# A change to a kernel

A Trainium2 kernel in raw Bass. Each change is traced through the code before it is run; then its result is given, and at the end why.

## The inputs

From the reference program:

~~~python
kernel_name = 'mk_adj_resnorm_d4_adj_r2_c4c572'
~~~

The reference program's inputs, by name, type and shape:

~~~text
x: float32 [2048, 256]
adj: float32 [2048, 2048]
L0_gnn_W: float32 [256, 256]
L0_gnn_b: float32 [256]
L1_gnn_weight: float32 [256, 256]
L1_gnn_bias: float32 [256]
L1_gnn_node_w: float32 [256, 1]
L1_gnn_edge_w: float32 [256, 256]
L2_gnn_W_sa: float32 [256, 256]
L2_gnn_a_sa: float32 [1, 512]
L2_gnn_W_gcnb: float32 [256, 256]
L2_gnn_b_gcnb: float32 [256]
L2_gnn_Wa: float32 [1, 512]
L2_gnn_ba: float32 [1]
L2_gnn_Wb: float32 [1, 512]
L2_gnn_bb: float32 [1]
L3_gnn_W: float32 [256, 256]
L3_gnn_b: float32 [256]
~~~

## The kernel

This version passes the check below. Parts that the changes do not touch are left out, as marked.

~~~python
from contextlib import ExitStack
import concourse.bass as bass
from concourse import mybir
F32 = mybir.dt.float32
F32R = mybir.dt.float32r
ACT = mybir.ActivationFunctionType
ALU = mybir.AluOpType
AX_X = mybir.AxisListType.X
RMAX = bass.bass_isa.ReduceOp.max
RADD = bass.bass_isa.ReduceOp.add
P = 128
N = 2048
D = 256
NT = N // P
DK = D // P
CW = 512
NC = N // CW
TC = CW // P
UJ = 4
NU = NT // UJ
HJ = 2
NH = NT // HJ
SLOTS0 = 4
HS = 4
# ... lines 25 to 28 left out
class Steps:
# ... lines 30 to 34 left out
    def wait(self):
        self.engine.wait_ge(self.semaphore, self.base + self.count)
    def restart(self, base):
        self.base, self.count = base, 0
def flat(ap):
    return ap.rearrange("p o d -> p (o d)")
def one(t):
    return bass.ds(t, 1)
# ... lines 43 to 79 left out
def graph_kernel(nc, T):
    with ExitStack() as ctx:
        def sb(stack, name, shape, dt=F32):
            return stack.enter_context(nc.sbuf_tensor(name, shape, dt))
        def sem(name):
            return ctx.enter_context(nc.semaphore(name))
        X = sb(ctx, "X", [P, NT, D])
# ... lines 87 to 100 left out
        PS = ctx.enter_context(nc.psum_tensor("PS", [P, 8, CW], F32))
        flat_ring = ring[:, :, :].rearrange("p a b -> p (a b)")
# ... lines 103 to 107 left out
        made = sem("const_made")
        gw_loaded, avec_made, wlr_out, gw_made = sem("gw_loaded"), sem("avec_made"), sem("wlr_out"), sem("gw_made")
        dve_steps = sem("dve_steps")
        steps = Steps(nc.vector, dve_steps)
        def load_all(sp, plan, loaded):
            for dst, src in plan:
                sp.dma_start(dst, src, allow_slow_non_contiguous=True).then_inc(loaded, 16)
        def weight(name):
            return T[name].rearrange("(k p) n -> p k n", p=P)
        def wait_apart(eng, semaphore, value):
            if not isinstance(value, int):
                value = eng.snap(value)
                eng.compute_val(value)
            eng.wait_ge(made, 4)
            eng.wait_ge(semaphore, value)
        def split_unit(v, src, q, features_split):
            t = slice(UJ * q, UJ * q + UJ)
            steps(v.tensor_copy(UH[:, t, :], src[:, t, :]))
            steps.wait()
            v.tensor_tensor(UL[:, t, :], src[:, t, :], UH[:, t, :].bitcast(F32),
                            ALU.subtract).then_inc(features_split, 1)
        def tile_product(pe, jt, mh, ml, bank):
            last = None
            for k in range(DK):
                fc = slice(k * P, k * P + P)
                for n, (u, m) in enumerate(((UH, mh), (UH, ml), (UL, mh))):
                    last = pe.matmul(PS[:, bank + k, :], u[:, jt, fc], m,
                                     start=(jt == 0 and n == 0), stop=(jt == NT - 1 and n == 2))
            return last
        def half_unit(pe, h, mh, ml, bank):
# ... lines 138 to 148 stand in the diff
                steps(v.bn_stats(stats[:, j, :], flat(X[:, one(t), :])))
            wait_apart(v, steps.semaphore, steps.base + steps.count)
            for j in range(len(tiles)):
                steps(v.bn_aggr(mv[:, j, :], stats[:, j, :]))
            steps.wait()
            n = len(tiles)
            v.tensor_scalar(rstd[:, 0:n], mv[:, 0:n, 1], EPS_LN, None, ALU.add).then_inc(var_ready, 1)
# ... lines 156 to 158 left out
        def normalise(v, tiles, index, roots_ready, normed):
            v.wait_ge(roots_ready, index + 1)
            for j, t in enumerate(tiles):
                Xt = flat(X[:, one(t), :])
                v.tensor_scalar(Xt, Xt, mv[:, j, 0:1], rstd[:, j:j + 1],
                                ALU.subtract, ALU.mult).then_inc(normed, 1)
        def chunk_tiles(c):
            return [c * TC + j for j in range(TC)]
        normed0 = sem("normed_0")
        with ExitStack() as lay:
# ... lines 169 to 171 left out
            TT = sb(lay, "TT0", [P, 2, CW])
# ... lines 173 to 271 left out
        def _(act):
# ... lines 273 to 283 left out
            def high(n):
# ... lines 285 to 299 left out
        def _(pe):
            pe.wait_ge(gw_loaded, 32)
            pe.wait_ge(avec_made, 2 * DK)
            for h in range(2):
                for k in range(DK):
                    last = pe.matmul(PS[:, 7, h * D:h * D + D], avec[:, (2 * h + k) * P:(2 * h + k) * P + P],
                                     WsaT[:, k, :], start=(k == 0), stop=(k == DK - 1))
            last.then_inc(wlr_out, 1)
            def degrees(c):
# ... lines 309 to 313 left out
                for j in range(TC):
                    last = pe.matmul(PS[:, 7, j:j + 1], TT[:, 0, j * P:j * P + P], ones[:, 0:1],
                                     start=True, stop=True)
                last.then_inc(deg_out, 1)
            def transform(c):
# ... lines 319 to 321 left out
                for k in range(DK):
                    for j in range(TC):
                        last = pe.transpose(PS[:, transpose_bank(c, k), j * P:j * P + P],
# ... lines 325 to 327 left out
                for p in range(2):
                    for j in range(2):
                        for k in range(DK):
                            last = pe.matmul(PS[:, xw_bank(c, p), j * D:j * D + D],
# ... lines 332 to 334 left out
            def product(n):
# ... lines 336 to 344 left out
                for i in range(TC):
                    cols = slice(i * P, i * P + P)
                    for k, (m, u) in enumerate(((MH, UH), (MH, UL), (ML, UH))):
                        last = pe.matmul(PS[:, 2 * c + i // 2, (i % 2) * D:(i % 2) * D + D],
# ... lines 349 to 365 left out
        def _(v):
# ... lines 367 to 390 left out
            def low(n):
# ... lines 392 to 420 left out
            for n in range(len(products0)):
# ... lines 422 to 431 left out
                low(n)
                for c in range(NC - 1):
                    if AHEAD <= n - last_tile[c] < AHEAD + TC:
                        take_rows(c, n - last_tile[c] - AHEAD)
                    if n == last_tile[c] + AHEAD + TC:
# ... lines 437 to 454 stand in the diff
            WH = sb(lay, "WH", [P, NT, P], F32R)
            WL = sb(lay, "WL", [P, NT, P], F32R)
            SH = sb(lay, "SH", [P, 2, DK, P], F32R)
            SL = sb(lay, "SL", [P, 2, DK, P], F32R)
            row_dots = sb(lay, "row_dots", [P, 4, D])
            logit = sb(lay, "logit", [P, NT])
            natt = sb(lay, "natt", [P, NT])
            small1 = sb(lay, "small1", [P, 8])
            mx = sb(lay, "mx", [P, 2, NC])
            nmax = sb(lay, "nmax", [P, 2])
            Z = sb(lay, "Z", [P, 2])
# ... lines 466 to 472 stand in the diff
        logit_exp, logit_sum = sem("logit_exp"), sem("logit_sum")
# ... lines 474 to 479 left out
        rows_read1 = sem("rows_read_1")
        var1, roots1, multiplied = sem("var_1"), sem("roots_1"), sem("multiplied")
        jobs = []
        for some in (range(NC - 1), range(NC - 1, NC)):
# ... lines 484 to 501 stand in the diff
            sp.wait_ge(low0, last_tile[0] + 1)
            sp.wait_ge(deg_odd, 2 * ADDS)
            def load(t, s):
                if later(t, 2):
                    sp.wait_ge(weighted, t - 1)
                sp.dma_start(arow[:, s, :], adj_rows[one(t), :, :].rearrange("o p n -> (o p) n"))\
                  .then_inc(arow_loaded[s], 16)
            load(0, 0)
# ... lines 510 to 516 stand in the diff
                load(g * 2, 0)
# ... lines 518 to 529 stand in the diff
                    for j in range(TC):
# ... lines 531 to 547 stand in the diff
                    pe.wait_ge(staged, t + 1)
                if later(t, 1):
                    pe.wait_ge(masked, (t - 1) * NC + c + 1)
                cols = slice(c * CW, c * CW + CW)
                for k in range(DK):
                    for n, (a, b) in enumerate(((SH, HH), (SH, HL), (SL, HH))):
                        last = pe.matmul(PS[:, c, :], a[:, s, k, :], b[:, k, cols],
                                         start=(k == 0 and n == 0), stop=(k == DK - 1 and n == 2))
                last.then_inc(scored, 1)
            def turn(t, s, g):
# ... lines 558 to 562 left out
                for r in range(UJ):
                    jt = UJ * g + r
                    last = pe.transpose(PS[:, 4 + g % 2, r * P:r * P + P],
                                        S[:, s, jt * P:jt * P + P], ident[:, :])
                last.then_inc(turned, 1)
            def weigh(t, s):
                if later(t, 2):
                    pe.wait_ge(rows_read1, t - 1)
                for g in range(NU):
                    pe.wait_ge(turned_low, t * NU + g + 1)
                    for r in range(UJ):
                        jt = UJ * g + r
                        for n, (w, u) in enumerate(((WH, UH), (WH, UL), (WL, UH))):
                            last = pe.matmul(PS[:, 6 + s, 0:D], w[:, jt, :], u[:, jt, :],
                                             start=(jt == 0 and n == 0),
                                             stop=(jt == NT - 1 and n == 2))
                last.then_inc(summed, 1)
            def tile(t, s):
                score(t, s, 0)
                score(t, s, 1)
                turn(t - 1, 1 - s, 0)
                score(t, s, 2)
                turn(t - 1, 1 - s, 1)
                score(t, s, 3)
                turn(t - 1, 1 - s, 2)
# ... lines 588 to 594 stand in the diff
            tile(2, 0)
# ... lines 596 to 601 left out
            for g in range(NU):
                turn(NT - 1, 1, g)
            weigh(NT - 1, 1)
        def sum_dots(act, t):
            wait_apart(act, multiplied, t * 4 + 4)
            for g in range(4):
                act.activation(row_dots[:, g, :], row_dots[:, g, :], ACT.Copy,
                               accum_out=flat(dots[:, one(t), g:g + 1])).then_inc(dots_taken, 1)
        @parts.scalar
        def _(act):
            for n, job in enumerate(jobs):
                act.wait_ge(job_done, n + 1)
                act.activation(job_target(job)[0], PS[:, n % BANKS1, :], ACT.Copy).then_inc(job_act, 1)
            act.wait_ge(logit_gmax, 1)
            act.activation(natt[:, :], logit[:, :], ACT.Exp, bias=small1[:, 2:3],
                           accum_out=small1[:, 3:4]).then_inc(logit_exp, 1)
# ... lines 618 to 621 left out
            def high(t, s):
                for g in range(NU):
                    act.wait_ge(turned, t * NU + g + 1)
                    act.activation(WH[:, UJ * g:UJ * g + UJ, :].rearrange("p t i -> p (t i)"),
                                   PS[:, 4 + g % 2, :], ACT.Copy).then_inc(turned_high, 1)
# ... lines 627 to 637 left out
            with act.Fori(2, NT // 2 - 1) as g:
                for s in (1, 0):
                    high(g * 2 + 1 - s, 1 - s)
                    exponent(g * 2 + 2 - s, s)
                    sum_dots(act, g * 2 - 1 - s)
            high(NT - 2, 0)
# ... lines 644 to 647 left out
            copy_left(act, 0)
# ... lines 649 to 654 stand in the diff
            pool.partition_all_reduce(small1[:, 4:5], small1[:, 3:4], P, RADD).then_inc(logit_sum, 1)
# ... lines 656 to 659 left out
            def multiply(t):
# ... lines 661 to 663 left out
                for g in range(4):
                    pool.tensor_tensor(row_dots[:, g, :], flat(X[:, one(t), :]), GW[:, g, :],
                                       ALU.mult).then_inc(multiplied, 1)
# ... lines 667 to 679 left out
            low_half(pool, 0, 2, raw_half(2))
# ... lines 681 to 708 stand in the diff
                cols = bass.ds(t * P, P)
                steps(v.tensor_scalar(SH[:, s, :, :], HH[:, :, cols].bitcast(F32), 1.0, None, ALU.mult))
                v.tensor_scalar(SL[:, s, :, :], HL[:, :, cols].bitcast(F32), 1.0, None,
                                ALU.mult).then_inc(staged, 1)
            def mask_bias(t, s, turns):
                v.wait_ge(arow_loaded[s], turns * 16 + 16)
                steps(v.tensor_scalar(bias_m[:, :], arow[:, s, :], 0.0, NEG_BIG, ALU.is_le, ALU.mult))
            def mask(t, s, c):
                cols = slice(c * CW, c * CW + CW)
                wait_apart(v, scored, t * NC + c + 1)
                v.tensor_tensor_reduce(S[:, s, cols], PS[:, c, :], bias_m[:, cols], 1.0, -3.0e38,
                                       ALU.add, ALU.max, mx[:, s, c:c + 1]).then_inc(masked, 1)
            def row_max(t, s):
                v.wait_ge(masked, t * NC + NC)
                v.tensor_reduce(nmax[:, s:s + 1], mx[:, s, :], AX_X, ALU.max,
                                negate=True).then_inc(max_ready, 1)
            def low(t, s, g):
                v.wait_ge(turned_high, t * NU + g + 1)
                w = slice(UJ * g, UJ * g + UJ)
                v.tensor_tensor(WL[:, w, :].rearrange("p t i -> p (t i)"), PS[:, 4 + g % 2, :],
                                WH[:, w, :].rearrange("p t i -> p (t i)").bitcast(F32),
                                ALU.subtract).then_inc(turned_low, 1)
# ... lines 731 to 748 left out
            def normalise_tile(t, s):
                v.wait_ge(roots1, t + 1)
                Xt = flat(X[:, one(t), :])
                v.tensor_scalar(Xt, Xt, mv[:, s, 0:1], rstd[:, s:s + 1],
                                ALU.subtract, ALU.mult).then_inc(normed1, 1)
            TILE_STEPS = 6
            def tile(t, s, half):
# ... lines 756 to 758 left out
                mask(t, s, 1)
                low(t - 1, 1 - s, 0)
                mask(t, s, 2)
                low(t - 1, 1 - s, 1)
                mask(t, s, 3)
                row_max(t, s)
                low(t - 1, 1 - s, 2)
                low(t - 1, 1 - s, 3)
# ... lines 767 to 770 left out
                take_rows(t - 1, 1 - s)
# ... lines 772 to 786 stand in the diff
            steps.wait()
# ... lines 788 to 802 left out
            for g in range(NU):
                low(NT - 1, 1, g)
            normalise_tile(NT - 2, 0)
            mask_half(v, 0, 0)
# ... lines 807 to 821 stand in the diff
            MH2 = sb(lay, "MH2", [P, HS, HJ, CW], F32R)
# ... lines 823 to 847 stand in the diff
        nsr_made, diag_made, left_out, left_copied = sem("nsr_made"), sem("diag_made"), sem("left_out"), sem("left_copied")
# ... lines 849 to 851 left out
        att_high, att_low = sem("att_high"), sem("att_low")
        z_half, z_added = sem("z_half"), sem("z_added")
        adj_done, att_done = sem("adj_done"), sem("att_done")
        copied_a, copied_e = sem("copied_a"), sem("copied_e")
        rows_out2, rows_read2 = sem("rows_out_2"), sem("rows_read_2")
# ... lines 857 to 859 left out
        rows_out3, rows_read3, normed3, stored = sem("rows_out_3"), sem("rows_read_3"), sem("normed_3"), sem("stored")
        var3, roots3 = sem("var_3"), sem("roots_3")
        C3 = NC
        N_W2 = 16 * 9
# ... lines 864 to 876 stand in the diff
                    sp.wait_ge(weighted, NT - 1 + q)
# ... lines 878 to 880 left out
                sp.dma_start(ring[:, UJ * (q % 2):UJ * (q % 2) + UJ, :], adj_units[q, :, :, bass.ds(c * CW, CW)])\
                  .then_inc(unit_loaded[q % 2], 16)
            load(0, 0)
# ... lines 884 to 891 stand in the diff
                for q in range(NU):
                    load(c, q)
            def load3(c, q):
                if isinstance(c, int):
                    last = (NC - 1) * NH + 2 * (q + 2) + 2 if q < 2 else NC * NH
                    sp.wait_ge(att_masked, last)
                    if q < 2:
                        sp.wait_ge(half_low, last)
                else:
# ... lines 901 to 906 stand in the diff
                for q in range(NU):
                    load3(c, q)
            for c in range(NC):
                sp.wait_ge(normed3, TC * (c + 1))
                t = slice(TC * c, TC * c + TC)
                sp.dma_start(out_rows[:, t, :], X[:, t, :]).then_inc(stored, 16)
            sp.wait_ge(stored, 16 * NC)
        def low_half(eng, c, h, raw):
            eng.wait_ge(half_high, c * NH + h + 1)
            eng.tensor_tensor(ML2[:, h % HS, :, :], raw, MH2[:, h % HS, :, :].bitcast(F32),
                              ALU.subtract).then_inc(half_low, 1)
        @parts.gpsimd
        def _(pool):
            def low(c, h):
                low_half(pool, c, h, raw_half(h))
            def add_z(c, h):
                s = h % 2
                if h:
                    pool.wait_ge(z_added, c * NH + h)
                elif later(c, 1):
                    pool.wait_ge(z_added, c * NH)
# ... lines 928 to 970 left out
        def split_low(v, q, high, features):
            v.wait_ge(high, q + 1)
            t = slice(UJ * q, UJ * q + UJ)
            v.tensor_tensor(UL[:, t, :], X[:, t, :], UH[:, t, :].bitcast(F32), ALU.subtract).then_inc(features, 1)
# ... lines 975 to 987 left out
        def copy_left(act, c):
            act.wait_ge(left_out, c + 1)
            act.activation(sleft[:, c * CW:c * CW + CW], PS[:, 2 + c % 2, :], ACT.Copy).then_inc(left_copied, 1)
        @parts.scalar
        def _(act):
            def high(c, h):
                high_half(act, c, h)
            def copy_a(c):
                act.wait_ge(adj_done, c * NH + NH)
# ... lines 997 to 1009 stand in the diff
            def tanh_mix(c):
                act.wait_ge(mix_in, c + 1)
                act.activation(RA[:, :, :], RA[:, :, :], ACT.Tanh, scale=0.5).then_inc(mix_tanh, 1)
            exponents(act, 0, 0)
            sum_dots(act, NT - 3)
            act.wait_ge(summed, NT)
            split_high(act, 0, normed1, high2)
            split_high(act, 1, normed1, high2)
            high(0, 2)
            exponents(act, 0, 1)
            high(0, 3)
# ... lines 1021 to 1053 left out
            def high3_half(c, h):
                act.wait_ge(unit3_loaded[h // 2], c * 16 + 16)
                act.wait_ge(adj_done, c * NH + NC * NH + h - HS + 1)
# ... lines 1057 to 1073 left out
            def copy_a3(c):
                wait_apart(act, adj_done, c * NH + NC * NH + NH)
                if isinstance(c, int) and c == 0:
                    act.wait_ge(rows_out2, NC * TC)
# ... lines 1078 to 1084 stand in the diff
                copy_a3(c - 1)
                for h in range(3, NH):
# ... lines 1087 to 1091 left out
        def left_rows(pe, c):
# ... lines 1093 to 1095 left out
            pe.matmul(PS[:, 2 + c % 2, :], ones[:, :], diag[:, c % 2, :],
                      start=True, stop=True).then_inc(left_out, 1)
        @parts.tensor
        def _(pe):
            def adj(c, h):
                pe.wait_ge(half_low, c * NH + h + 1)
# ... lines 1102 to 1108 stand in the diff
                if h == 0:
# ... lines 1110 to 1126 stand in the diff
                adj(c, 6)
                att(c, 4)
# ... lines 1129 to 1139 left out
            for h in range(4, NH):
                att(0, h - 4)
# ... lines 1142 to 1148 stand in the diff
                adj(c, 2)
                rows(c - 1, 0)
# ... lines 1151 to 1166 left out
            def adj3(c, h):
# ... lines 1168 to 1170 left out
                for r in range(HJ):
                    jt = HJ * h + r
                    for k in range(DK):
                        fc = slice(k * P, k * P + P)
                        for n, (u, m) in enumerate(((UH, MH2), (UH, ML2), (UL, MH2))):
                            last = pe.matmul(flat(PS[:, one(c * 2 + k), :]), u[:, jt, fc], m[:, h % HS, r, :],
                                             start=(jt == 0 and n == 0), stop=(jt == NT - 1 and n == 2))
# ... lines 1178 to 1193 stand in the diff
                rows3(c - 1, 0)
                rows3(c - 1, 1)
# ... lines 1196 to 1202 left out
        def right_scores(v, q):
            t = slice(UJ * q, UJ * q + UJ)
            v.wait_ge(dots_taken, 4 * UJ * (q + 1))
            v.tensor_scalar(nsr[:, t], dots[:, t, 1], -1.0, None, ALU.mult).then_inc(nsr_made, 1)
            v.tensor_scalar(nsr01[:, t], dots[:, t, 1], -0.01, None, ALU.mult).then_inc(nsr_made, 1)
        def left_diagonals(v, c):
            if c >= 2:
                v.wait_ge(left_out, c - 1)
            for j in range(TC):
                v.tensor_scalar(diag[:, c % 2, j * P:j * P + P], ident[:, :],
                                dots[:, c * TC + j, 0:1], None, ALU.mult).then_inc(diag_made, 1)
        def mask_half(v, c, h):
# ... lines 1215 to 1220 left out
            if later(u, 2):
                v.wait_ge(z_added, u - 1)
                v.wait_ge(att_low, u - 1)
            v.scalar_tensor_tensor(out=EM[:, s, :, :].rearrange("p r w -> p (r w)"),
                                   in0=raw_half(h).rearrange("p r w -> p (r w)"),
                                   scalar=0.0, in1=Eb.rearrange("p r w -> p (r w)"),
                                   op0=ALU.not_equal, op1=ALU.mult).then_inc(att_masked, 1)
        def split_half(v, c, h):
# ... lines 1229 to 1231 left out
            if later(u, HS):
                v.wait_ge(att_done, u - HS + 1)
            v.tensor_copy(EH[:, h % HS, :, :], EM[:, s, :, :]).then_inc(att_high, 1)
            v.wait_ge(att_high, u + 1)
            v.tensor_tensor(EL[:, h % HS, :, :], EM[:, s, :, :], EH[:, h % HS, :, :].bitcast(F32),
                            ALU.subtract).then_inc(att_low, 1)
        @parts.vector
        def _(v):
# ... lines 1240 to 1245 stand in the diff
                steps(v.tensor_copy(gate[:, j, :], PS[:, 4 + j % 2, D:D + 2]))
                v.tensor_copy(RE[:, j, :], PS[:, 6 + j % 2, 0:D + 1]).then_inc(rows_read2, 1)
            def add_gates(c):
                steps.wait()
                v.tensor_tensor(gate[:, :, :], gate[:, :, :], dots[:, bass.ds(c * TC, TC), 2:4],
                                ALU.add).then_inc(gates_in, 1)
            def mix_rows(c):
                v.wait_ge(rows_read2, 2 * TC * (c + 1))
                steps(v.tensor_scalar(zr[:, :], RE[:, :, D], EPS_ATT, None, ALU.add))
                steps.wait()
                steps(v.reciprocal(zr[:, :], zr[:, :]))
                v.wait_ge(gates_tanh, c + 1)
                steps(v.tensor_scalar(gate[:, :, :], gate[:, :, :], 0.5, 0.5, ALU.mult, ALU.add))
                steps.wait()
                steps(v.tensor_tensor(zr[:, :], zr[:, :], gate[:, :, 0], ALU.mult))
                steps.wait()
                for j in range(TC):
                    steps(v.tensor_scalar(RE[:, j, 0:D], RE[:, j, 0:D], zr[:, j:j + 1], None, ALU.mult))
                steps.wait()
# ... lines 1265 to 1269 left out
            def take_rows(c):
                v.wait_ge(mix_tanh, c + 1)
                steps(v.tensor_scalar(RA[:, :, :], RA[:, :, :], 0.5, 0.5, ALU.mult, ALU.add))
                steps.wait()
# ... lines 1274 to 1276 left out
            def add_bias3(q):
                if q == 0:
                    v.wait_ge(w3_loaded, 32)
                v.wait_ge(features3, q + 1)
                for t in range(UJ * q, UJ * q + UJ):
                    steps(v.scalar_tensor_tensor(out=X[:, t, :], in0=bias3[:, :], scalar=deg[:, t:t + 1],
                                                 in1=X[:, t, :], op0=ALU.mult, op1=ALU.add))
# ... lines 1284 to 1291 left out
            attention(0, 2)
            split_low(v, 3, high2, features2)
            right_scores(v, 3)
            left_diagonals(v, 3)
# ... lines 1296 to 1301 stand in the diff
            steps.wait()
# ... lines 1303 to 1310 stand in the diff
                        attention(c, 4 + j)
                add_gates(c - 1)
                mix_rows(c - 1)
                attention(c, 7)
                take_rows(c - 1)
                assert steps.count == PER_CHUNK
# ... lines 1317 to 1322 stand in the diff
            copy_rows(NC - 1, 2)
            copy_rows(NC - 1, 3)
            add_gates(NC - 1)
            split_low(v, 1, high3, features3)
            split_low(v, 2, high3, features3)
            mix_rows(NC - 1)
# ... lines 1329 to 1338 stand in the diff
                v.wait_ge(rows_out3, c * TC + j + 1)
                Xt = flat(X[:, one(c * TC + j), :])
                v.tensor_tensor(Xt, flat(PS[:, one(c * 2 + j % 2), 0:D]), Xt, ALU.add).then_inc(rows_read3, 1)
            def row_variances3(c):
                wait_apart(v, rows_read3, c * TC + TC)
                variances(v, chunk_tiles(c), var3)
# ... lines 1345 to 1351 stand in the diff
                low3(c, 6)
                take_rows3(c - 1, 2)
                take_rows3(c - 1, 3)
                row_variances3(c - 1)
                assert steps.count == 2 * TC
                low3(c, 7)
# ... lines 1358 to 1363 stand in the diff
            normalise(v, chunk_tiles(NC - 1), NC - 1, roots3, normed3)
        parts.run(nc)
def kernel(x, adj, L0_gnn_W, L0_gnn_b, L1_gnn_weight, L1_gnn_bias, L1_gnn_node_w, L1_gnn_edge_w,
# ... lines 1367 to 1371 left out
    arrays = {
        "x": x, "adj": adj, "adjT": np.transpose(adj), "W0T": np.transpose(L0_gnn_W), "b0": L0_gnn_b,
        "weight": L1_gnn_weight, "b1": L1_gnn_bias, "node_w": L1_gnn_node_w, "edge_w": L1_gnn_edge_w,
        "W_sa": L2_gnn_W_sa, "W_saT": np.transpose(L2_gnn_W_sa), "a_sa": L2_gnn_a_sa,
        "W_gcnb": L2_gnn_W_gcnb, "b_gcnb": L2_gnn_b_gcnb, "Wa": L2_gnn_Wa, "ba": L2_gnn_ba,
# ... lines 1377 to 1380 left out
    T = {name: nc.dram_tensor(name, a.shape, mybir.dt.from_np(a.dtype), kind="ExternalInput").ap()
         for name, a in arrays.items()}
    T["out"] = nc.dram_tensor("out", (N, D), F32, kind="ExternalOutput").ap()
# ... lines 1384 to 1386 left out
~~~

## The check

Each version is built for the chip and then run in the instruction-level simulator with its race detector on. The run must end, and the outputs must be finite and agree with the reference within bounds. A version can fail by a data race, a semaphore race, a deadlock, NaN or inf, wrong values, a read of memory that it has not written, or a refusal by the build. The simulator fills memory that was never written with NaN and refuses most reads of bytes that still belong to an earlier tile.

## Change 1, to the kernel above

~~~diff
--- before.py
+++ after.py
@@ -138,11 +138,16 @@
             for r in range(HJ):
                 last = tile_product(pe, HJ * h + r, mh[:, r, :], ml[:, r, :], bank)
             return last
-        def small_product(pe, bank, TT, W, j, width=D):
+        def small_product(pe, out, TH, TL, WH, WL, j):
             for k in range(DK):
-                last = pe.matmul(PS[:, bank, 0:width], TT[:, k, j * P:j * P + P], W[:, k, :],
-                                 start=(k == 0), stop=(k == DK - 1))
+                for n, (t, w) in enumerate(((TH, WH), (TH, WL), (TL, WH))):
+                    last = pe.matmul(out, t[:, k, j * P:j * P + P], w[:, k, :],
+                                     start=(k == 0 and n == 0), stop=(k == DK - 1 and n == 2))
             return last
+        def split_weights(v, raw, high, low, made):
+            steps(v.tensor_copy(high, raw))
+            steps.wait()
+            v.tensor_tensor(low, raw, high.bitcast(F32), ALU.subtract).then_inc(made, 1)
         def variances(v, tiles, var_ready):
             wait_apart(v, steps.semaphore, steps.base + steps.count)
             for j, t in enumerate(tiles):
@@ -437,18 +442,26 @@
                         row_variances(c)
                     if n == last_tile[c] + AHEAD + TC + 2:
                         normalise(v, chunk_tiles(c), c, roots0, normed0)
+            v.wait_ge(w1_loaded, 64)
+            split_weights(v, Wedge_raw, EdgeH[:, :, :], EdgeL[:, :, :], w1_split)
+            split_weights(v, Wsup_raw, SupH[:, :, :], SupL[:, :, :], w1_split)
             for j in range(TC):
                 take_rows(NC - 1, j)
             row_variances(NC - 1)
+            for n in range(3):
+                job_low(v, n)
             normalise(v, chunk_tiles(NC - 1), NC - 1, roots0, normed0)
         normed1, dots_taken = sem("normed_1"), sem("dots_taken")
         summed, weighted = sem("summed"), sem("weighted")
         with ExitStack() as lay:
-            Wedge = sb(lay, "Wedge", [P, DK, D])
-            Wsup = sb(lay, "Wsup", [P, DK, D])
+            EdgeH = sb(lay, "EdgeH", [P, DK, D], F32R)
+            EdgeL = sb(lay, "EdgeL", [P, DK, D], F32R)
+            SupH = sb(lay, "SupH", [P, DK, D], F32R)
+            SupL = sb(lay, "SupL", [P, DK, D], F32R)
             nodew = sb(lay, "nodew", [P, D])
             bias1 = sb(lay, "bias1", [P, D])
-            XT = sb(lay, "XT", [P, DK, N])
+            XTH = sb(lay, "XTH", [P, DK, N], F32R)
+            XTL = sb(lay, "XTL", [P, DK, N], F32R)
             HH = sb(lay, "HH", [P, DK, N], F32R)
             HL = sb(lay, "HL", [P, DK, N], F32R)
             bias_m = sb(lay, "bias_m", [P, N])
@@ -466,7 +479,9 @@
             scale1 = sb(lay, "scale1", [P, 2])
         arow = flat_ring[:, 0:2 * N].rearrange("p (s n) -> p s n", s=2)
         S = flat_ring[:, 2 * N:4 * N].rearrange("p (s n) -> p s n", s=2)
-        w1_loaded = sem("w1_loaded")
+        Wedge_raw, Wsup_raw = (flat_ring[:, (2 * N + i * DK * D):(2 * N + (i + 1) * DK * D)].rearrange(
+            "p (k d) -> p k d", k=DK) for i in range(2))
+        w1_loaded, w1_split, bias_added1 = sem("w1_loaded"), sem("w1_split"), sem("bias_added_1")
         arow_loaded = [sem(f"arow_loaded{i}") for i in range(2)]
         job_done, job_act, job_dve = sem("job_done"), sem("job_act"), sem("job_dve")
         logits_ready, logit_max, logit_gmax = sem("logits_ready"), sem("logit_max"), sem("logit_gmax")
@@ -484,18 +499,21 @@
             for kind in ("turn", "edge"):
                 jobs += [(kind, c, k) for c in some for k in range(DK)]
             jobs += [("support", t, 0) for c in some for t in range(c * TC, c * TC + TC, 2)]
-        split_count = [sum(j[0] != "turn" for j in jobs[:n + 1]) for n in range(len(jobs))]
         turns_done = {c: max(n for n, j in enumerate(jobs) if j[:2] == ("turn", c)) + 1 for c in range(NC)}
         BANKS1 = 6
         def job_target(job):
             kind, i, k = job
             cols = slice(i * CW, i * CW + CW)
             if kind == "turn":
-                return XT[:, k, cols], None
+                return XTH[:, k, cols], XTL[:, k, cols]
             if kind == "edge":
                 return HH[:, k, cols], HL[:, k, cols]
             return (UH[:, i:i + 2, :].rearrange("p t d -> p (t d)"),
                     UL[:, i:i + 2, :].rearrange("p t d -> p (t d)"))
+        def job_low(v, n):
+            hi, lo = job_target(jobs[n])
+            v.wait_ge(job_act, n + 1)
+            v.tensor_tensor(lo, PS[:, n % BANKS1, :], hi.bitcast(F32), ALU.subtract).then_inc(job_dve, 1)
         @parts.sync
         def _(sp):
             sp.wait_ge(high0, last_tile[0] + 1)
@@ -510,7 +528,7 @@
             load(1, 1)
             sp.wait_ge(high0, last_tile[1] + 1)
             sp.wait_ge(low0, last_tile[1] + 1)
-            load_all(sp, [(Wedge[:, :, :], weight("edge_w")), (Wsup[:, :, :], weight("weight")),
+            load_all(sp, [(Wedge_raw, weight("edge_w")), (Wsup_raw, weight("weight")),
                           (nodew[:, :], T["node_w"].rearrange("d o -> (d o)").partition_broadcast(P)),
                           (bias1[:, :], T["b1"].partition_broadcast(P))], w1_loaded)
             with sp.Fori(1, NT // 2) as g:
@@ -518,12 +536,10 @@
                 load(g * 2 + 1, 1)
         @parts.tensor
         def _(pe):
-            pe.wait_ge(w1_loaded, 64)
             for n, (kind, i, k) in enumerate(jobs):
                 if n >= BANKS1:
                     pe.wait_ge(job_act, n - BANKS1 + 1)
-                    if split_count[n - BANKS1]:
-                        pe.wait_ge(job_dve, split_count[n - BANKS1])
+                    pe.wait_ge(job_dve, n - BANKS1 + 1)
                 bank = PS[:, n % BANKS1, :]
                 if kind == "turn":
                     pe.wait_ge(normed0, TC * i + TC)
@@ -531,17 +547,16 @@
                         last = pe.transpose(bank[:, j * P:j * P + P],
                                             X[:, i * TC + j, k * P:k * P + P], ident[:, :])
                 elif kind == "edge":
-                    pe.wait_ge(job_act, turns_done[i])
+                    pe.wait_ge(w1_split, 2)
+                    pe.wait_ge(job_dve, turns_done[i])
+                    cols = slice(i * CW, i * CW + CW)
                     for kk in range(DK):
-                        last = pe.matmul(bank, Wedge[:, kk, k * P:k * P + P],
-                                         XT[:, kk, i * CW:i * CW + CW],
-                                         start=(kk == 0), stop=(kk == DK - 1))
+                        for m, (w, x) in enumerate(((EdgeH, XTH), (EdgeH, XTL), (EdgeL, XTH))):
+                            last = pe.matmul(bank, w[:, kk, k * P:k * P + P], x[:, kk, cols],
+                                             start=(kk == 0 and m == 0), stop=(kk == DK - 1 and m == 2))
                 else:
                     for h in range(2):
-                        for kk in range(DK):
-                            last = pe.matmul(bank[:, h * D:h * D + D],
-                                             XT[:, kk, (i + h) * P:(i + h) * P + P], Wsup[:, kk, :],
-                                             start=(kk == 0), stop=(kk == DK - 1))
+                        last = small_product(pe, bank[:, h * D:h * D + D], XTH, XTL, SupH, SupL, i + h)
                 last.then_inc(job_done, 1)
             def score(t, s, c):
                 if c == 0:
@@ -588,7 +603,7 @@
                 turn(t - 1, 1 - s, 3)
                 weigh(t - 1, 1 - s)
             pe.wait_ge(job_act, len(jobs))
-            pe.wait_ge(job_dve, split_count[-1])
+            pe.wait_ge(job_dve, len(jobs))
             for c in range(NC):
                 score(0, 0, c)
             tile(1, 1)
@@ -649,6 +664,10 @@
             high(NT - 1, 1)
         @parts.gpsimd
         def _(pool):
+            pool.wait_ge(logits_ready, NT)
+            pool.wait_ge(job_done, turns_done[NC - 1])
+            for t in range(NT):
+                pool.tensor_tensor(X[:, t, :], X[:, t, :], bias1[:, :], ALU.add).then_inc(bias_added1, 1)
             pool.wait_ge(logit_max, 1)
             pool.partition_all_reduce(small1[:, 1:2], small1[:, 0:1], P, RMAX).then_inc(logit_max, 1)
             pool.wait_ge(logit_exp, 1)
@@ -681,28 +700,20 @@
             multiply(NT - 1)
         @parts.vector
         def _(v):
-            v.wait_ge(w1_loaded, 64)
-            v.wait_ge(normed0, NT)
-            for t in range(NT):
+            def node_logit(t):
                 v.tensor_tensor_reduce(S[:, t // 8, (t % 8) * D:(t % 8) * D + D], X[:, t, :],
                                        nodew[:, :], 1.0, 0.0, ALU.mult, ALU.add,
                                        logit[:, t:t + 1]).then_inc(logits_ready, 1)
+            v.wait_ge(normed0, NT)
+            v.wait_ge(w1_split, 2)
+            for n in range(3, len(jobs)):
+                job_low(v, n)
+                if n >= 7 and n < 7 + NT:
+                    node_logit(n - 7)
             v.wait_ge(logits_ready, NT)
             v.tensor_reduce(small1[:, 0:1], logit[:, :], AX_X, ALU.max).then_inc(logit_max, 1)
-            for n, job in enumerate(jobs):
-                hi, lo = job_target(job)
-                if lo is not None:
-                    v.wait_ge(job_act, n + 1)
-                    v.tensor_tensor(lo, PS[:, n % BANKS1, :], hi.bitcast(F32),
-                                    ALU.subtract).then_inc(job_dve, 1)
-                if n == 8:
-                    v.wait_ge(logit_max, 2)
-                    v.tensor_scalar(small1[:, 2:3], small1[:, 1:2], -1.0, None, ALU.mult).then_inc(logit_gmax, 1)
-                if n >= 10 and n < 10 + NC - 1:
-                    add_bias(v, n - 10)
-            v.wait_ge(job_dve, split_count[-1])
+            v.wait_ge(job_dve, len(jobs))
             v.wait_ge(job_act, len(jobs))
-            steps.wait()
             def stage(t, s):
                 if later(t, 2):
                     v.wait_ge(scored, (t - 1) * NC)
@@ -772,15 +783,18 @@
                 steps.wait()
             stage(0, 0)
             mask_bias(0, 0, 0)
-            add_bias(v, NC - 1)
+            v.wait_ge(logit_max, 2)
+            v.tensor_scalar(small1[:, 2:3], small1[:, 1:2], -1.0, None, ALU.mult).then_inc(logit_gmax, 1)
+            steps.wait()
+            for c in range(NC):
+                mask(0, 0, c)
+            row_max(0, 0)
             v.wait_ge(logit_sum, 1)
             steps(v.reciprocal(small1[:, 5:6], small1[:, 4:5]))
             steps.wait()
             steps(v.tensor_scalar(natt[:, :], natt[:, :], small1[:, 5:6], None, ALU.mult))
             steps.wait()
-            for c in range(NC):
-                mask(0, 0, c)
-            row_max(0, 0)
+            v.wait_ge(bias_added1, NT)
             stage(1, 1)
             mask_bias(1, 1, 0)
             weight_rows(0, 0)
@@ -807,15 +821,11 @@
             take_rows(NT - 1, 1)
             split_low(v, 0, high2, features2)
             normalise_tile(NT - 1, 1)
-        def add_bias(v, c):
-            v.wait_ge(job_done, turns_done[c])
-            v.wait_ge(logits_ready, NT)
-            for t in chunk_tiles(c):
-                steps(v.tensor_tensor(X[:, t, :], X[:, t, :], bias1[:, :], ALU.add))
         with ExitStack() as lay:
-            Wgcn = sb(lay, "Wgcn", [P, DK, D + 2])
-            Wsa = sb(lay, "Wsa", [P, DK, D])
-            W3T = sb(lay, "W3T_sb", [P, DK, D])
+            GcnH = sb(lay, "GcnH", [P, DK, D + 2], F32R)
+            GcnL = sb(lay, "GcnL", [P, DK, D + 2], F32R)
+            SaH = sb(lay, "SaH", [P, DK, D], F32R)
+            SaL = sb(lay, "SaL", [P, DK, D], F32R)
             bg = sb(lay, "bg", [P, D])
             bias3 = sb(lay, "bias3", [P, D])
             gate_b = sb(lay, "gate_b", [P, 2])
@@ -823,25 +833,33 @@
             ML2 = sb(lay, "ML2", [P, HS, HJ, CW], F32R)
             sleft = sb(lay, "sleft", [P, N])
             EM = sb(lay, "EM", [P, 2, HJ, CW])
-            TA = sb(lay, "TA", [P, DK, CW])
+            TAH = sb(lay, "TAH", [P, DK, CW], F32R)
             EH = sb(lay, "EH", [P, HS, HJ, CW], F32R)
             Zacc = sb(lay, "Zacc", [P, CW])
             Zsum = sb(lay, "Zsum", [P, CW])
+            RE = sb(lay, "RE", [P, TC, D + 1])
+            TAL = sb(lay, "TAL", [P, DK, CW], F32R)
+            EL = sb(lay, "EL", [P, HS, HJ, CW], F32R)
+            TEH = sb(lay, "TEH", [P, DK, CW], F32R)
+            TEL = sb(lay, "TEL", [P, DK, CW], F32R)
             RA = sb(lay, "RA", [P, TC, D])
-            RE = sb(lay, "RE", [P, TC, D + 1])
-            EL = sb(lay, "EL", [P, HS, HJ, CW], F32R)
-            TE = sb(lay, "TE", [P, DK, CW])
             nsr = sb(lay, "nsr", [P, NT])
             nsr01 = sb(lay, "nsr01", [P, NT])
             gate = sb(lay, "gate", [P, TC, 2])
             zr = sb(lay, "zr", [P, TC])
-        diag = TE
+        diag = RA[:, :, :].rearrange("p (a b) d -> p a (b d)", a=2)
+        flat_RE = RE[:, :, :].rearrange("p a b -> p (a b)")
+        Wgcn_raw = flat_RE[:, 0:DK * (D + 2)].rearrange("p (k d) -> p k d", k=DK)
+        Wsa_raw = flat_RE[:, DK * (D + 2):DK * (2 * D + 2)].rearrange("p (k d) -> p k d", k=DK)
+        W3_raw = Zacc[:, :].rearrange("p (k d) -> p k d", k=DK)
         def raw_half(h):
             return ring[:, HJ * (h % 4):HJ * (h % 4) + HJ, :]
         def exp_half(which, h):
             first = NT // 2 + 4 * which + HJ * (h % 2)
             return ring[:, first:first + HJ, :]
         w2_loaded, w3_loaded = sem("w2_loaded"), sem("w3_loaded")
+        w2_split, w3_split = sem("w2_split"), sem("w3_split")
+        low_a, low_e = sem("low_a"), sem("low_e")
         unit_loaded = [sem(f"unit_loaded{i}") for i in range(2)]
         unit3_loaded = [sem(f"unit3_loaded{i}") for i in range(NU)]
         high2, features2, high3, features3 = sem("high_2"), sem("features_2"), sem("high_3"), sem("features_3")
@@ -864,13 +882,13 @@
         @parts.sync
         def _(sp):
             sp.wait_ge(job_done, len(jobs))
-            plan = [(Wsa[:, :, :], weight("W_sa")), (Wgcn[:, :, 0:D], weight("W_gcnb")),
+            plan = [(Wsa_raw, weight("W_sa")), (Wgcn_raw[:, :, 0:D], weight("W_gcnb")),
                     (bg[:, :], T["b_gcnb"].partition_broadcast(P)),
                     (gate_b[:, 0:1], T["ba"].partition_broadcast(P)),
                     (gate_b[:, 1:2], T["bb"].partition_broadcast(P))]
             for g, name in enumerate(("Wa", "Wb")):
                 for k in range(DK):
-                    plan.append((Wgcn[:, k, D + g:D + g + 1],
+                    plan.append((Wgcn_raw[:, k, D + g:D + g + 1],
                                  T[name][0, k * P:k * P + P].rearrange("(p o) -> p o", o=1)))
             def load(c, q):
                 if isinstance(c, int) and c == 0 and q < 2:
@@ -884,8 +902,8 @@
             load(0, 1)
             sp.wait_ge(job_act, len(jobs))
             sp.wait_ge(logits_ready, NT)
+            sp.wait_ge(summed, NT)
             load_all(sp, plan, w2_loaded)
-            load_all(sp, [(W3T[:, :, :], weight("W3T")), (bias3[:, :], T["b3"].partition_broadcast(P))], w3_loaded)
             load(0, 2)
             load(0, 3)
             with sp.Fori(1, NC) as c:
@@ -901,6 +919,8 @@
                     sp.wait_ge(half_low, c * NH + NC * NH - NH + 2 * q + 2)
                 sp.dma_start(ring[:, UJ * q:UJ * q + UJ, :], adj_units[q, :, :, bass.ds(c * CW, CW)])\
                   .then_inc(unit3_loaded[q], 16)
+            sp.wait_ge(z_added, NC * NH)
+            load_all(sp, [(W3_raw, weight("W3T")), (bias3[:, :], T["b3"].partition_broadcast(P))], w3_loaded)
             for q in range(NU):
                 load3(0, q)
             with sp.Fori(1, NC) as c:
@@ -997,13 +1017,13 @@
                 if later(c, 1):
                     act.wait_ge(rows_out2, c * TC)
                 for k in range(DK):
-                    act.activation(TA[:, k, :], PS[:, k, :], ACT.Copy).then_inc(copied_a, 1)
+                    act.activation(TAH[:, k, :], PS[:, k, :], ACT.Copy).then_inc(copied_a, 1)
             def copy_e(c):
                 act.wait_ge(att_done, c * NH + NH)
                 if later(c, 1):
                     act.wait_ge(rows_out2, c * TC)
                 for k in range(DK):
-                    act.activation(TE[:, k, :], PS[:, 2 + k, :], ACT.Copy).then_inc(copied_e, 1)
+                    act.activation(TEH[:, k, :], PS[:, 2 + k, :], ACT.Copy).then_inc(copied_e, 1)
             def tanh_gates(c):
                 act.wait_ge(gates_in, c + 1)
                 act.activation(gate[:, :, :], gate[:, :, :], ACT.Tanh, scale=0.5).then_inc(gates_tanh, 1)
@@ -1078,7 +1098,7 @@
                 else:
                     wait_apart(act, rows_out3, c * TC)
                 for k in range(DK):
-                    act.activation(TA[:, k, :], flat(PS[:, one(c * 2 + k), :]), ACT.Copy).then_inc(copied_a, 1)
+                    act.activation(TAH[:, k, :], flat(PS[:, one(c * 2 + k), :]), ACT.Copy).then_inc(copied_a, 1)
             def chunk3(c):
                 for h in range(3):
                     high3_half(c, h)
@@ -1102,7 +1122,7 @@
                 if isinstance(c, int) and c == 0:
                     pe.wait_ge(features2, h // 2 + 1)
                 if h == 0 and later(c, 1):
-                    pe.wait_ge(copied_a, c * DK)
+                    pe.wait_ge(low_a, c * DK)
                 half_unit(pe, h, MH2[:, h % HS, :, :], ML2[:, h % HS, :, :], 0).then_inc(adj_done, 1)
             def att(c, h):
                 pe.wait_ge(att_low, c * NH + h + 1)
@@ -1110,17 +1130,17 @@
                     if isinstance(c, int) and c == 0:
                         pe.wait_ge(left_copied, NC)
                     else:
-                        pe.wait_ge(copied_e, c * DK)
+                        pe.wait_ge(low_e, c * DK)
                 half_unit(pe, h, EH[:, h % HS, :, :], EL[:, h % HS, :, :], 2).then_inc(att_done, 1)
             def rows(c, j):
                 if j == 0:
-                    pe.wait_ge(copied_a, c * DK + DK)
-                    pe.wait_ge(copied_e, c * DK + DK)
+                    pe.wait_ge(low_a, c * DK + DK)
+                    pe.wait_ge(low_e, c * DK + DK)
                     pe.wait_ge(z_added, c * NH + NH)
                 if later(c * TC + j, 2):
                     pe.wait_ge(rows_read2, 2 * (c * TC + j) - 2)
-                small_product(pe, 4 + j % 2, TA, Wgcn, j, D + 2)
-                small_product(pe, 6 + j % 2, TE, Wsa, j)
+                small_product(pe, PS[:, 4 + j % 2, 0:D + 2], TAH, TAL, GcnH, GcnL, j)
+                small_product(pe, PS[:, 6 + j % 2, 0:D], TEH, TEL, SaH, SaL, j)
                 pe.matmul(PS[:, 6 + j % 2, D:D + 1], Zsum[:, j * P:j * P + P], ones[:, 0:1],
                           start=True, stop=True).then_inc(rows_out2, 1)
             def last_halves(c):
@@ -1142,7 +1162,7 @@
                 adj(0, h)
             for h in range(4, NH):
                 att(0, h)
-            pe.wait_ge(w2_loaded, N_W2)
+            pe.wait_ge(w2_split, 2)
             def chunk(c):
                 adj(c, 0)
                 adj(c, 1)
@@ -1178,16 +1198,14 @@
                 last.then_inc(adj_done, 1)
             def rows3(c, j):
                 if j == 0:
-                    pe.wait_ge(copied_a, c * DK + NC * DK + DK)
+                    pe.wait_ge(low_a, c * DK + NC * DK + DK)
                 if j >= 2:
                     pe.wait_ge(rows_read3, c * TC + j - 1)
-                for k in range(DK):
-                    last = pe.matmul(flat(PS[:, one(c * 2 + j % 2), 0:D]), TA[:, k, j * P:j * P + P],
-                                     W3T[:, k, :], start=(k == 0), stop=(k == DK - 1))
-                last.then_inc(rows_out3, 1)
-            pe.wait_ge(w3_loaded, 32)
+                small_product(pe, flat(PS[:, one(c * 2 + j % 2), 0:D]), TAH, TAL, SaH, SaL, j)\
+                    .then_inc(rows_out3, 1)
             for h in range(NH):
                 adj3(0, h)
+            pe.wait_ge(w3_split, 1)
             with pe.Fori(1, NC) as c:
                 adj3(c, 0)
                 adj3(c, 1)
@@ -1240,6 +1258,11 @@
             def attention(c, h):
                 mask_half(v, c, h)
                 split_half(v, c, h)
+            def low_of(c, TH, TL, bank, copied, low):
+                v.wait_ge(copied, c * DK + DK)
+                for k in range(DK):
+                    v.tensor_tensor(TL[:, k, :], PS[:, bank + k, :], TH[:, k, :].bitcast(F32),
+                                    ALU.subtract).then_inc(low, 1)
             def copy_rows(c, j):
                 v.wait_ge(rows_out2, c * TC + j + 1)
                 v.tensor_tensor(RA[:, j, :], PS[:, 4 + j % 2, 0:D], bg[:, :], ALU.add).then_inc(rows_read2, 1)
@@ -1296,6 +1319,8 @@
             for h in range(3, NH - 1):
                 attention(0, h)
             v.wait_ge(w2_loaded, N_W2)
+            split_weights(v, Wgcn_raw, GcnH[:, :, :], GcnL[:, :, :], w2_split)
+            split_weights(v, Wsa_raw, SaH[:, :, :], SaL[:, :, :], w2_split)
             for g in range(2):
                 steps(v.tensor_scalar(dots[:, :, 2 + g], dots[:, :, 2 + g], gate_b[:, g:g + 1], None, ALU.add))
             attention(0, NH - 1)
@@ -1303,8 +1328,12 @@
             entry = steps.count
             with v.Fori(1, NC) as c:
                 steps.restart(entry + (c - 1) * PER_CHUNK)
-                for h in range(4):
-                    attention(c, h)
+                attention(c, 0)
+                low_of(c - 1, TAH, TAL, 0, copied_a, low_a)
+                attention(c, 1)
+                attention(c, 2)
+                low_of(c - 1, TEH, TEL, 2, copied_e, low_e)
+                attention(c, 3)
                 for j in range(TC):
                     copy_rows(c - 1, j)
                     if j < TC - 1:
@@ -1317,6 +1346,8 @@
                 normalise(v, chunk_tiles(c - 1), c - 1, roots2, normed2)
             steps.restart(0)
             steps.count = entry + (NC - 1) * PER_CHUNK
+            low_of(NC - 1, TAH, TAL, 0, copied_a, low_a)
+            low_of(NC - 1, TEH, TEL, 2, copied_e, low_e)
             copy_rows(NC - 1, 0)
             copy_rows(NC - 1, 1)
             split_low(v, 0, high3, features3)
@@ -1329,10 +1360,18 @@
             take_rows(NC - 1)
             normalise(v, chunk_tiles(NC - 1), NC - 1, roots2, normed2)
             split_low(v, 3, high3, features3)
+            v.wait_ge(rows_out2, NT)
+            v.wait_ge(w3_loaded, 32)
+            split_weights(v, W3_raw, SaH[:, :, :], SaL[:, :, :], w3_split)
             for q in range(NU):
                 add_bias3(q)
             steps.wait()
             v.wait_ge(half_low, NC * NH + NH)
+            def low_a3(c):
+                wait_apart(v, copied_a, c * DK + NC * DK + DK)
+                for k in range(DK):
+                    v.tensor_tensor(TAL[:, k, :], flat(PS[:, one(c * 2 + k), :]), TAH[:, k, :].bitcast(F32),
+                                    ALU.subtract).then_inc(low_a, 1)
             def low3(c, h):
                 low_half(v, c + C3, h, ring[:, HJ * h:HJ * h + HJ, :])
             def take_rows3(c, j):
@@ -1345,7 +1384,10 @@
             entry = steps.count
             with v.Fori(1, NC) as c:
                 steps.restart(entry + (c - 1) * (2 * TC))
-                for h in range(6):
+                for h in range(3):
+                    low3(c, h)
+                low_a3(c - 1)
+                for h in range(3, 6):
                     low3(c, h)
                 take_rows3(c - 1, 0)
                 take_rows3(c - 1, 1)
@@ -1358,6 +1400,7 @@
                 normalise(v, chunk_tiles(c - 1), c - 1, roots3, normed3)
             steps.restart(0)
             steps.count = entry + (NC - 1) * 2 * TC
+            low_a3(NC - 1)
             for j in range(TC):
                 take_rows3(NC - 1, j)
             row_variances3(NC - 1)
~~~

### Trace

1. Hunks in order.
- `small_product` takes an output and four split operands; `split_weights` is new.
- Layer-0 vector tail: waits `w1_loaded` 64, splits the edge and support weights, runs `job_low` 0..2.
- Layout 1: `EdgeH/L`, `SupH/L`, `XTH/XTL` replace `Wedge`, `Wsup`, `XT`. The raw weights move to `flat_ring[4096:5120]`; new semaphores `w1_split`, `bias_added1`.
- Jobs: every job has a low part; `job_dve` counts all of them; edge jobs wait on `w1_split` and `job_dve`.
- gpsimd adds `bias1` to `X`; vector interleaves `node_logit` and defers `logit_gmax`.
- Layout 2: split weights, `TAL`, `TEH`, `TEL`; reordered `RE`, `EL`, `RA`; `diag` aliases `RA`; raw weights in `RE` and `Zacc`.
- sync: `summed` NT before the plan, `z_added` NC*NH before W3.
- PE waits on `low_a`, `low_e`, `w2_split`, `w3_split`; vector gains `low_of`, `low_a3` and three splits.

2. Job counts. For chunks 0..2 there are 6 turns (n=0..5), 6 edges (6..11), 6 supports (12..17); chunk 3 gives 18,19 / 20,21 / 22,23. That is 24 jobs; `turns_done` = 2, 4, 6, 20. `node_logit(n - 7)` runs for n=7..22, exactly 16 tiles.

3. Can `job_low(v, 0)` in the layer-0 tail block? It waits `job_act` 1. PE jobs 0..2 need `normed0` 4 or 8, signalled inside the product loop. No cycle.

4. First bank reuse: n=6 writes bank 0 after `job_act` 1 and `job_dve` 1. Edge 0 also waits `job_dve` 2, both low parts of chunk 0. Middle: n=11 waits `job_dve` 6; vector supplies `job_low(5)` from job 5, already issued. Last: n=20 waits 20, supplied by `job_low(19)`. `job_low` waits ACT's copy, so ACT and vector do not read one bank together. Closed by `pe.wait_ge(job_dve, n - BANKS1 + 1)`.

5. Raw weights in the ring. 4096..5119 floats are ring slots 8 and 9, also `S[:, 0, 0:1024]`. The load follows `high0` and `low0` at `last_tile[1] + 1`. Whether those cover layer 0's last use of slots 8 and 9 depends on omitted lines. Inside layer 1, `node_logit(0)` overwrites the bytes only after `v.wait_ge(w1_split, 2)`, so the split reads are done.

6. Bias on gpsimd. It reads `X` after `logits_ready` 16 and `job_done` 20, so logits and transposes have finished with the old values. `bias1` arrival is implied because vector passed `w1_loaded` 64 before any logit. `weight_rows(0, 0)` follows `v.wait_ge(bias_added1, NT)`. The max chain is vector 1, pool 2, vector negates, ACT exponent, pool sum; PE's scores wait only `staged`. No cycle.

7. Layout 1 in bytes: Edge and Sup 0–8192, `nodew` and `bias1` to 10240, `XTH` to 26624, `XTL` to 43008, `HH` to 59392, `HL` to 75776, `bias_m` to 83968, `WH` to 92160, `WL` to 100352, `SH` and `SL` to 104448, `row_dots` to 108544, then small buffers. `nodew` and `bias1` are DMA targets moved 4 KiB up over layer-0 buffers whose lines are partly omitted; this cannot be decided.

8. Layout 2, unpadded: Gcn and Sa to 8224, `bg`, `bias3`, `gate_b` to 10280, `MH2` 26664, `ML2` 43048, `sleft` 51240, `EM` 59432, `TAH` 63528, `EH` 79912, `Zacc` 81960, `Zsum` 84008, `RE` 88120, `TAL` 92216, `EL` 108600, `TEH` 112696, `TEL` 116792, `RA` 120888. Is the raw load into `RE` early? `RE` lies on `WH`, and `sp.wait_ge(summed, NT)` follows the last `weigh`. `diag` in `RA` lies above layout 1's end, so early diagonals touch nothing live. The raw parts fit: 516 + 512 = 1028 = 4 * 257.

9. Does `EL` collide? Slots 0 and 1 cover `WL`; vector wrote `take_rows(NT - 1, 1)` after the last sum. Slot 3 (104504–108600) covers `row_dots`, and `attention(0, 3)` follows `right_scores(v, 3)`, which waits `dots_taken` 64. Slot 2 (100408–104504) reaches 56 bytes into `row_dots[:, 0]`, and `attention(0, 2)` comes before that wait. It needs exponents from ACT; if ACT takes the last `sum_dots` first, the access is ordered. Those ACT lines are omitted, so this stays open.

10. Would the added `summed` wait hold back something `summed` needs? Loads (0,0) and (0,1) are issued before it; (0,2) reuses slots for work after the last `weigh`. Closed. `w2_loaded` counts nine DMAs, 144.

11. Split rows. `adj(c, 0)` waits `low_a` 2c, and vector gives it after `attention(c, 0)`, whose `EH` slot needs `att(c-1, 4)`; all of chunk c-1's `att` are issued before `chunk(c)`. `rows(c - 1, 0)` waits `low_e`, given after `attention(c, 2)`. No printed cycle; ACT's placement of `copy_a` among exponents is omitted. `TAL` for c is rewritten after `copied_a`, which waits `rows_out2` 4c, so PE has read the earlier values.

12. `split_weights` into Gcn and Sa precedes `pe.wait_ge(w2_split, 2)`. `RE` is rewritten by `copy_rows` only after `rows_out2`, hence after the splits. `W3_raw` fills `Zacc` after all 32 additions; `SaH` is overwritten after `rows_out2` 16, and PE completes matmuls in program order, as the Trainium skill states for TensorE.

13. Layer 3: `rows3(c, 0)` waits `low_a` 2c+10, so both reads of banks 2c and 2c+1 precede the overwrite. `low_a3(c - 1)` sits after low halves 0..2, matching ACT's `copy_a3(c - 1)` after three highs. The tail calls `low_a3(NC - 1)` once: 8 + 8 in all.

14. Operands: all new products pair F32R with F32R, width at most 512, outputs in one bank; gpsimd touches SBUF only. Each subtraction has one PSUM input. Space is tight, but the context total cannot be formed from printed lines.

15. The only concrete suspicion is `EL` slot 2 against `row_dots`, a possible data race that omitted ACT order decides. Everything printed closes; the riskiest new access that closes is the load into `RE`, by `sp.wait_ge(summed, NT)`. A pass is somewhat more likely.

Verdict before the run: it passes the check (chance of passing: 62 in 100).

### Result

The version failed with a data race.

~~~text
RaceCondition: Single-core race (core 0)
WRITE(EL) without proper synchronization with prior op WRITE(row_dots) which is Activation instruction #268, but this WRITE is only synchronized with Activation instructions through #266.
Prior Instruction I-843 : ACT Activation wait:S[multiplied]>=64 out=[dt.float32@row_dots_set:[[1024, 128], [1, 256]], dt.float32@dots_set+60:[[64, 128], [1, 1]]] in=[dt.float32@row_dots_set:[[1024, 128], [1, 256]], 0, 1, 0] func=ActivationFunctionType.Copy  update:S[dots_taken]++1
Current Instruction I-2189 : DVE TensorTensor wait:S[att_high]>=3 out=[dt.float32r@EL_set+2048:[[4096, 128], [1, 1024]]] in=[dt.float32@EM_set:[[2048, 128], [1, 1024]], dt.float32@EH_set+2048:[[4096, 128], [1, 1024]]] op=AluOpType.subtract  update:S[att_low]++1
~~~

## Trying a fix

Step 9 found this fault. `I-2189` writes `EL_set+2048`, slot 2; `I-843`, Activation #268, writes `row_dots[:, 0]` and `dots_set+60`, tile 15. Ordering reaches only #266. Slot 2 must end below `row_dots`: placing `EL` before `TAL` supplies that without a wait that omitted ACT order could block.

~~~diff
--- before.py
+++ after.py
@@ -839,6 +839,6 @@
             Zsum = sb(lay, "Zsum", [P, CW])
             RE = sb(lay, "RE", [P, TC, D + 1])
+            EL = sb(lay, "EL", [P, HS, HJ, CW], F32R)
             TAL = sb(lay, "TAL", [P, DK, CW], F32R)
-            EL = sb(lay, "EL", [P, HS, HJ, CW], F32R)
             TEH = sb(lay, "TEH", [P, DK, CW], F32R)
             TEL = sb(lay, "TEL", [P, DK, CW], F32R)
~~~

Unpadded, `EL` becomes 88120–104504, so slot 2 ends at 100408, below `row_dots` at 104448. Slot 3 still touches it, but follows the `dots_taken` wait for 64. `TAL` covers `row_dots`, first written in the chunk loop. Slot 0 now touches `WH`, whose readers likely finished before `take_rows(NT - 1, 1)`. The space total and counts stay equal; a later race or ordering fault hidden by this one is the main risk. Chance of passing: 80 in 100.

The patched version passed the check.

The run confirms that the new order removes the reported race and brings none that the check sees; the patched version was not run on a chip. The patch cures the fault by addresses and gives up nothing of the change. "`TAL` covers `row_dots`" is inexact: unpadded, it starts 56 bytes in and ends 56 bytes into `logit`. That the readers of `WH` finish before `take_rows(NT - 1, 1)` rested on left-out lines.

## Why change 1 failed

Bytes shared by two layouts need an ordered last use before the new first write. The Trainium skill's architecture page says that engines run in parallel and synchronize only through semaphores. Before the change, unpadded sums put `EL` at 90152, above `row_dots` (83968 to 88064), so addresses protected these lines. A chip can be harmed (not run): dots or `EL` can be corrupted.

The trace in hindsight. Step 9 found the exact place: "Slot 2 (100408–104504) reaches 56 bytes into `row_dots[:, 0]`", before the `dots_taken` wait. It then left the suspicion open on ACT's order, and step 15 forecast a pass.

The printed ACT lines already lean against that order. From `sum_dots(act, NT - 3)` through `split_high`, `high(0, 2)`, `exponents(act, 0, 1)` and `high(0, 3)` there is no later `sum_dots`, so tiles 14 and 15 come after it if tiles go in order. The exponents that half 2 needs are those of `exponents(act, 0, 2)`, and by the message waiting for them does not cover the last sum.

Step 9 also omits that slot 1 reaches 56 bytes into `SH`; in the patched version slot 2 does so instead, and the check passed. Step 14 is wrong that each subtraction has one PSUM input: the one in `split_weights` reads `raw` and `high`, both in SBUF, which does no harm. Step 6 is too broad in saying that PE's scores wait only `staged`: under `if later(t, 1)` they also wait for `masked`.

To carry over. When buffers of a layout that reuses earlier bytes are resized or reordered, work out the byte range of each slot, and for each old buffer it touches, even by a few bytes, find the wait, or other ordering, that puts its last use before the first write of the new buffer.
